# Layer-0 split between matrix-product blocks and gathered blocks, build order of the count matrices, and hand-over of the team `h1` buffer

A Trainium2 kernel in Tile, reviewed for correctness before it was run.

## The reference

~~~python
import numpy as np
import jax
import jax.numpy as jnp
def _softmax(x, axis=-1):
    return jax.nn.softmax(x, axis=axis)
def _gelu(x):
    return jax.nn.gelu(x, approximate=True)
def _silu(x):
    return jax.nn.silu(x)
def _sigmoid(x):
    return jax.nn.sigmoid(x)
def _layernorm(x, axis=-1, eps=1e-05):
    m = jnp.mean(x, axis=axis, keepdims=True)
    v = jnp.var(x, axis=axis, keepdims=True)
    return (x - m) / jnp.sqrt(v + eps)
def _scatter_add(tgt, idx, src, axis=0):
    return tgt.at[idx].add(src)
def _segment_sum(src, seg, n):
    return jax.ops.segment_sum(src, seg, n)
kernel_name = 'mk_gnn_preln_d1_gnn_r8_e49cb8'
def setup_inputs(seed: int=0):
    np.random.seed(seed)
    _w = jnp.asarray
    def _rec_inputs():
        import jax
        import jax.numpy as jnp
        _gk = jax.random.key(seed)
        x = -0.0003713 + 1 * jax.random.normal(jax.random.fold_in(_gk, 1), (6250, 256), jnp.float32)
        src = jax.random.randint(jax.random.fold_in(_gk, 2), (100000,), 0, 6250, jnp.int32)
        dst = jax.random.randint(jax.random.fold_in(_gk, 3), (100000,), 0, 6250, jnp.int32)
        _o = jnp.argsort(dst, stable=True)
        src = src[_o]
        dst = dst[_o]
        return (x, src, dst)
    x, src, dst = _rec_inputs()
    def _L0_gnn_setup():
        import jax, jax.numpy as jnp
        import numpy as np
        N = 6250
        E = 100000
        C = 256
        NOUT = 64
        NL = 4
        def _glorot(key, shape):
            fan_in, fan_out = (shape[-2], shape[-1])
            lim = np.sqrt(6.0 / (fan_in + fan_out)).astype(np.float32)
            return jax.random.uniform(key, shape, jnp.float32, -lim, lim)
        key = jax.random.key(seed)
        ks = jax.random.split(key, 16)
        inp = {'x': jax.random.normal(ks[0], (N, C), jnp.float32), 'src': jax.random.randint(ks[1], (E,), 0, N, jnp.int32), 'dst': jax.random.randint(ks[2], (E,), 0, N, jnp.int32), 'W1s': _glorot(ks[3], (NL - 1, C, C)), 'b1s': jax.random.normal(ks[4], (NL - 1, C), jnp.float32) * 0.01, 'W2s': _glorot(ks[5], (NL - 1, C, C)), 'b2s': jax.random.normal(ks[6], (NL - 1, C), jnp.float32) * 0.01, 'W3s': _glorot(ks[7], (NL - 1, C, C)), 'b3s': jax.random.normal(ks[8], (NL - 1, C), jnp.float32) * 0.01, 'cW1': _glorot(ks[9], (C, C)), 'cb1': jax.random.normal(ks[10], (C,), jnp.float32) * 0.01, 'cW2': _glorot(ks[11], (C, NOUT)), 'cb2': jax.random.normal(ks[12], (NOUT,), jnp.float32) * 0.01, 'cW3': _glorot(ks[13], (NOUT, C)), 'cb3': jax.random.normal(ks[14], (C,), jnp.float32) * 0.01}
        return inp
    _L0_gnn_all = _L0_gnn_setup()
    _L0_gnn_in = {k: v for k, v in _L0_gnn_all.items() if k in ('W1s', 'b1s', 'W2s', 'b2s', 'W3s', 'b3s', 'cW1', 'cb1', 'cW2', 'cb2', 'cW3', 'cb3')}
    del _L0_gnn_all
    return {'x': x, 'src': src, 'dst': dst, 'L0_gnn_W1s': _L0_gnn_in['W1s'], 'L0_gnn_b1s': _L0_gnn_in['b1s'], 'L0_gnn_W2s': _L0_gnn_in['W2s'], 'L0_gnn_b2s': _L0_gnn_in['b2s'], 'L0_gnn_W3s': _L0_gnn_in['W3s'], 'L0_gnn_b3s': _L0_gnn_in['b3s'], 'L0_gnn_cW1': _L0_gnn_in['cW1'], 'L0_gnn_cb1': _L0_gnn_in['cb1'], 'L0_gnn_cW2': _L0_gnn_in['cW2'], 'L0_gnn_cb2': _L0_gnn_in['cb2'], 'L0_gnn_cW3': _L0_gnn_in['cW3'], 'L0_gnn_cb3': _L0_gnn_in['cb3']}
def reference(x, src, dst, L0_gnn_W1s, L0_gnn_b1s, L0_gnn_W2s, L0_gnn_b2s, L0_gnn_W3s, L0_gnn_b3s, L0_gnn_cW1, L0_gnn_cb1, L0_gnn_cW2, L0_gnn_cb2, L0_gnn_cW3, L0_gnn_cb3):
    import jax
    import jax.numpy as jnp
    def _L0_gnn_ref(x, src, dst, W1s, b1s, W2s, b2s, W3s, b3s, cW1, cb1, cW2, cb2, cW3, cb3):
        import jax, jax.numpy as jnp
        import numpy as np
        N = 6250
        E = 100000
        C = 256
        NOUT = 64
        NL = 4
        def _glorot(key, shape):
            fan_in, fan_out = (shape[-2], shape[-1])
            lim = np.sqrt(6.0 / (fan_in + fan_out)).astype(np.float32)
            return jax.random.uniform(key, shape, jnp.float32, -lim, lim)
        def agg(h):
            return jax.ops.segment_sum(h[src], dst, num_segments=N)
        for l in range(NL - 1):
            h = x + agg(x)
            h = jax.nn.relu(h @ W1s[l] + b1s[l])
            h = jax.nn.relu(h @ W2s[l] + b2s[l])
            x = h @ W3s[l] + b3s[l]
        h = x + agg(x)
        h = jax.nn.relu(h @ cW1 + cb1)
        h = jax.nn.relu(h @ cW2 + cb2)
        return h @ cW3 + cb3
    h = jnp.maximum(_layernorm(x, axis=-1), 0.0)
    x = x + _L0_gnn_ref(h, src, dst, L0_gnn_W1s, L0_gnn_b1s, L0_gnn_W2s, L0_gnn_b2s, L0_gnn_W3s, L0_gnn_b3s, L0_gnn_cW1, L0_gnn_cb1, L0_gnn_cW2, L0_gnn_cb2, L0_gnn_cW3, L0_gnn_cb3)
    return x
_drawn_inputs = setup_inputs
def setup_inputs(seed=0):
    import zlib
    import numpy as np
    out = dict(_drawn_inputs(seed))
    spreads = {}
    factors = {'x': 36.531,
     'L0_gnn_b1s': 64.0,
     'L0_gnn_b2s': 39.015,
     'L0_gnn_b3s': 29.823,
     'L0_gnn_cb1': 200.0,
     'L0_gnn_cb2': 200.0,
     'L0_gnn_cb3': 200.0}
    for name, (base, spread) in spreads.items():
        noise = np.random.default_rng([zlib.crc32(name.encode()), seed]).standard_normal(out[name].shape)
        drawn = base * np.exp(spread * noise) if base else spread * noise
        out[name] = jnp.asarray(drawn.astype(out[name].dtype))
    for name, factor in factors.items():
        out[name] = (out[name] * factor).astype(out[name].dtype)
    return out
~~~

## The kernel before

This version passed the check below.

Parts that the change does not touch are left out, as marked.

~~~python
from contextlib import ExitStack
import concourse.bass as bass
import concourse.tile as tile
from concourse import mybir
from concourse.masks import make_identity
from concourse._compat import with_exitstack
F32 = mybir.dt.float32
I32 = mybir.dt.int32
U8 = mybir.dt.uint8
F32R = mybir.dt.float32r
BF16 = mybir.dt.bfloat16
AF = mybir.ActivationFunctionType
OP = mybir.AluOpType
PSUM = bass.MemoryType.PSUM
DRAM = bass.MemoryType.DRAM
P = 128
@with_exitstack
def any_edges(
    ctx: ExitStack,
    tc: tile.TileContext,
    x: bass.AP,
    src: bass.AP,
# ... lines 23 to 36 left out
):
    nc = tc.nc
    N, C = x.shape
    (E,) = src.shape
    NLAYER = W1s.shape[0]
    NOUT = cW2.shape[1]
    EPS = 1e-5
    KC = C // P
    NT = -(-N // P)
    LAST = N - (NT - 1) * P
    EC = -(-E // P)
    NB = NT + 1
    NTILE = (E + NT * (P - 1)) // P
    GR = 16
    NSLOT = -(-(NTILE + 1) // GR) * GR
    AHEAD = 8
    GN = 4
    groups = [(t, min(GN, NT - t)) for t in range(0, NT, GN)]
    const = ctx.enter_context(tc.tile_pool(name="const", bufs=1))
    dram = ctx.enter_context(tc.tile_pool(name="dram", bufs=1, space=DRAM))
    ident = const.tile([P, P], F32, name="ident")
    make_identity(nc, ident)
    iota_lo = const.tile([P, P], F32, name="iota_lo")
    nc.gpsimd.iota(iota_lo, pattern=[[1, P]], base=0, channel_multiplier=0,
                   allow_small_or_imprecise_dtypes=True)
    eps = const.tile([P, 1], F32, name="eps")
    nc.vector.memset(eps, EPS)
    zrow = const.tile([1, C], F32, name="zrow")
    nc.vector.memset(zrow, 0.0)
    acc = const.tile([P, NT * C], F32, name="acc")
    idx = const.tile([P, NSLOT], I32, name="idx")
    lo = const.tile([P, NSLOT], F32, name="lo")
    off = const.tile([1, NSLOT], I32, name="off")
    slots = dram.tile([P * NSLOT, 1], I32, name="slots")
    tables = [dram.tile([N + 1, C], F32, name=f"table{l}") for l in range(NLAYER + 1)]
# ... lines 72 to 83 left out
    def load_x(pool, t0, n):
        xt = pool.tile([P, GN, C], F32, name="xt", bufs=3)
# ... lines 86 to 90 left out
    def norm_relu(pool):
        for t0, n in groups:
            xt = load_x(pool, t0, n)
            for i in range(n):
                stats = pool.tile([P, nc.vector.BN_STATS_DIM], F32, name="stats")
                nc.vector.bn_stats(stats, xt[:, i, :])
                mv = pool.tile([P, nc.vector.BN_AGGR_DIM], F32, name="mv")
                nc.vector.bn_aggr(mv, stats)
                std = pool.tile([P, 1], F32, name="std")
                nc.scalar.activation(std, mv[:, 1:2], AF.Sqrt, bias=eps)
                rstd = pool.tile([P, 1], F32, name="rstd")
                nc.vector.reciprocal(rstd, std)
                h = pool.tile([P, C], F32, name="h")
# ... lines 104 to 107 left out
    with tc.tile_pool(name="prep", bufs=1) as prep, tc.tile_pool(
        name="norm", bufs=2
    ) as norm, tc.tile_pool(
        name="prep_ps", bufs=2, space=PSUM
    ) as pps, tc.tile_pool(name="prep_ps1", bufs=1, space=PSUM) as pps1:
        fill = prep.tile([P, NSLOT], I32, name="fill")
# ... lines 114 to 118 left out
        dst_i = prep.tile([P, EC], I32, name="dst_i")
        nc.vector.memset(dst_i, NT * P)
        src_i = prep.tile([P, EC], I32, name="src_i")
# ... lines 122 to 131 left out
        hi_i = prep.tile([P, EC], I32, name="hi_i")
        nc.vector.tensor_scalar(hi_i, dst_i, 7, None, op0=OP.arith_shift_right)
        hi = prep.tile([P, EC], F32, name="hi")
        nc.vector.tensor_copy(hi, hi_i)
        lo_i = prep.tile([P, EC], I32, name="lo_i")
        nc.vector.tensor_scalar(lo_i, dst_i, P - 1, None, op0=OP.bitwise_and)
        packed = prep.tile([P, EC], I32, name="packed")
        nc.vector.tensor_scalar(packed, src_i, 7, None, op0=OP.logical_shift_left)
        nc.vector.tensor_tensor(packed, packed, lo_i, OP.bitwise_or)
        ones = prep.tile([P, P], F32, name="ones")
        nc.vector.memset(ones, 1.0)
        ones_row = prep.tile([P, EC], F32, name="ones_row")
        nc.vector.memset(ones_row, 1.0)
        before_i = prep.tile([P, P], I32, name="before_i")
        nc.gpsimd.iota(before_i, pattern=[[1, P]], base=0, channel_multiplier=-1)
        before = prep.tile([P, P], F32, name="before")
        nc.vector.tensor_scalar(before, before_i, 0.0, None, op0=OP.is_gt)
        iota_t = prep.tile([P, NSLOT], F32, name="iota_t")
        nc.gpsimd.iota(iota_t, pattern=[[1, NSLOT]], base=0, channel_multiplier=0,
                       allow_small_or_imprecise_dtypes=True)
        eq = prep.tile([P, NB, EC], U8, name="eq")
        cnt = prep.tile([P, NB], F32, name="cnt")
# ... lines 154 to 156 left out
        tot = pps1.tile([P, NB], F32, name="tot")
        nc.tensor.matmul(tot, ones, cnt, start=True, stop=True)
        tiles_i = prep.tile([P, NB], I32, name="tiles_i")
        nc.vector.tensor_scalar(tiles_i, tot, float(P - 1), None, op0=OP.add)
        nc.vector.tensor_scalar(tiles_i, tiles_i, 7, None, op0=OP.arith_shift_right)
        tiles = prep.tile([P, NB], F32, name="tiles")
        nc.vector.tensor_copy(tiles, tiles_i)
        ends = prep.tile([P, NB], F32, name="ends")
        nc.vector.tensor_tensor_scan(ends, ones_row[:, :NB], tiles, 0.0, op0=OP.mult, op1=OP.add)
        base = prep.tile([P, NB], F32, name="base")
        nc.vector.tensor_sub(base, ends, tiles)
        nc.vector.tensor_scalar(base, base, float(P), -1.0, op0=OP.mult, op1=OP.add)
        prior = pps1.tile([P, NB], F32, name="prior")
        nc.tensor.matmul(prior, before, cnt, start=True, stop=True)
        nc.vector.tensor_add(base, base, prior)
        tot_t = pps1.tile([P, 1], F32, name="tot_t")
        nc.tensor.matmul(tot_t[:NB], cnt, ones[:, :1], start=True, stop=True)
        tt_i = prep.tile([P, 1], I32, name="tt_i")
        nc.vector.tensor_scalar(tt_i[:NB], tot_t[:NB], float(P - 1), None, op0=OP.add)
        nc.vector.tensor_scalar(tt_i[:NB], tt_i[:NB], 7, None, op0=OP.arith_shift_right)
        tt = prep.tile([P, 1], F32, name="tt")
        nc.vector.tensor_copy(tt[:NB], tt_i[:NB])
        start_t = pps1.tile([P, 1], F32, name="tot_t")
        nc.tensor.matmul(start_t[:NB], before[:NB, :NB], tt[:NB], start=True, stop=True)
        first = prep.tile([P, 1], F32, name="first")
        nc.vector.tensor_copy(first[:NB], start_t[:NB])
        begun = prep.tile([P, NSLOT], F32, name="begun")
        nc.vector.tensor_scalar(begun[:NT], iota_t[:NT], first[:NT, 0:1], None, op0=OP.is_ge)
        for s in range(0, NSLOT, 512):
            w = min(512, NSLOT - s)
            row = pps1.tile([1, 512], F32, name="row")
# ... lines 188 to 190 left out
        rank = prep.tile([P, EC], F32, name="rank")
        nc.vector.memset(rank, 0.0)
        for b in range(NB):
            run = pps.tile([P, EC], F32, name="run")
# ... lines 195 to 197 left out
        slot = prep.tile([P, EC], I32, name="slot")
        nc.vector.tensor_copy(slot, rank)
        lane = prep.tile([P, EC], I32, name="lane")
        nc.vector.tensor_scalar(lane, slot, P - 1, None, op0=OP.bitwise_and)
        nc.vector.tensor_scalar(slot, slot, 7, None, op0=OP.arith_shift_right)
        addr = prep.tile([P, EC], I32, name="addr")
# ... lines 204 to 216 left out
        held = prep.tile([P, NSLOT], I32, name="held")
        ld = nc.sync.dma_start(out=held, in_=slots.rearrange("(p t) one -> p (t one)", p=P))
        for st in scatters:
            tc.add_manual_dep(
# ... lines 221 to 225 left out
        held_lo = prep.tile([P, NSLOT], I32, name="held_lo")
        nc.vector.tensor_scalar(held_lo, held, P - 1, None, op0=OP.bitwise_and)
        nc.vector.tensor_copy(lo, held_lo)
    wpool = ctx.enter_context(tc.tile_pool(name="weights", bufs=1))
    def load_w(name, ap):
        k = ap.shape[0] // P
        w = wpool.tile([P, k, ap.shape[1]], F32, name=name)
        nc.scalar.dma_start(out=w, in_=ap.rearrange("(k p) n -> p k n", p=P))
        return w
    def load_b(name, ap):
        n = ap.shape[0]
        p = min(n, P)
        t = wpool.tile([p, n // p], F32, name=name)
# ... lines 239 to 241 left out
    def load_bcast(name, ap):
        t = wpool.tile([P, C], F32, name=name)
# ... lines 244 to 253 left out
    cw3 = wpool.tile([NOUT, C], F32, name="cw3")
# ... lines 255 to 257 left out
    work = ctx.enter_context(tc.tile_pool(name="work", bufs=2))
    gath = ctx.enter_context(tc.tile_pool(name="gath", bufs=24))
    hots = ctx.enter_context(tc.tile_pool(name="hots", bufs=AHEAD + 4))
    ps_e = ctx.enter_context(tc.tile_pool(name="ps_e", bufs=3, space=PSUM))
    ps_m = ctx.enter_context(tc.tile_pool(name="ps_m", bufs=5, space=PSUM))
    def aggregate(table):
        rows, hot, at = {}, {}, {}
        def ready(j):
            rows[j] = gath.tile([P, C], F32, name="rows")
# ... lines 267 to 270 left out
            hot[j] = hots.tile([P, P], F32, name="hot")
            nc.vector.tensor_scalar(hot[j], iota_lo, lo[:, j:j + 1], None, op0=OP.is_equal)
        with tc.manual_schedule(engines={mybir.EngineType.DVE}):
            for j in range(AHEAD):
                ready(j)
            for j in range(NTILE):
# ... lines 277 to 283 left out
                sums = ps_e.tile([P, C], F32, name="sums")
# ... lines 285 to 287 left out
    def dense(hin, k, w, b, m, width, name):
        mc = -(-m // P)
        mp = min(m, P)
        ht = work.tile([P, KC, GN * P], F32, name=name)
        for i in range(mc):
            ps = ps_m.tile([P, GN * P], F32, name="ps")
# ... lines 294 to 298 left out
    def mlp(weights, mid, table):
        w1, b1, w2, b2, w3, b3 = weights
        for t0, n in groups:
            width = n * P
            ht = work.tile([P, KC, GN * P], F32, name="ht")
            for c in range(KC):
                ps = ps_m.tile([P, GN * P], F32, name="ps")
# ... lines 306 to 311 left out
            if table is None:
# ... lines 313 to 315 left out
                o = work.tile([P, GN, C], F32, name="o")
            for i in range(0, n, 2):
                m = min(2, n - i)
                ps = ps_m.tile([P, 2, C], F32, name="ps")
# ... lines 320 to 362 left out
):
    nc = tc.nc
    N, C = x.shape
    (E,) = src.shape
    NLAYER = W1s.shape[0]
    NOUT = cW2.shape[1]
    EPS = 1e-5
    KC = C // P
    NT = -(-N // P)
    LAST = N - (NT - 1) * P
    GD = 4
    NSUB = 2 * NT
    GSUB = 64 // GD
    HW = NT * GD
    STEP = 64
    assert NT <= STEP and STEP * GD <= 256
    W = 512
    AHEAD = 3
    BATCH = 4
    Q = P // 4
    T = 17
    CUTS = ((3, 5), (7, 9), (11, 13), (0, T))
    ROUNDS = ((3, 1, -1, 0, 4, 2),)
    CH = 7
    assert NT % CH == 0
    EB = -(-E // P)
    NEAR = 10 * P
    EC = 892
    FULL = 112
    assert NSUB < P and FULL * EC < E <= FULL * EC + EC + 1
    gone = [(0, 4), (4, 4), (8, 4), (12, 4), (16, 4), (44, 4), (48, 1)]
    panels = [(20, 4), (24, 4), (28, 4), (32, 4), (36, 4), (40, 4), (44, 4)]
    solos = [[], [19], [19], [17, 18, 19]]
    stock = panels + [(b, 1) for b in max(solos, key=len)]
    place_of = {b + i: (p, i) for p, (b, n) in enumerate(stock) for i in range(n)}
    S0 = 2 * min(place_of)
    teams = [(18, 2), (20, 4), (24, 4), (28, 4), (32, 4), (36, 4), (40, 2), (42, 2)]
    made = [b + i for b, n in teams for i in range(n)]
    for i in range(panels[-1][1]):
        made.insert((4, 9, 14, 19)[i], panels[-1][0] + i)
    made.insert(25, 17)
    assert sorted(made) == sorted(place_of) and sum(gone[-3]) == panels[0][0] and gone[-2] == panels[-1] and all(n == gone[0][1] for _, n in gone[:-1]) and sorted(
        b + i for b, n in gone[:-2] + gone[-1:] + panels for i in range(n)) == list(range(NT))
    NQ = len(gone)
    PW = 4 * T
    left = [T * sum(n for _, n in gone[:q]) for q in range(NQ + 1)]
    const = ctx.enter_context(tc.tile_pool(name="const", bufs=1))
    dram = ctx.enter_context(tc.tile_pool(name="dram", bufs=1, space=DRAM))
    ps_g = ctx.enter_context(tc.tile_pool(name="ps_g", bufs=1, space=PSUM))
    ps_m = ctx.enter_context(tc.tile_pool(name="ps_m", bufs=2, space=PSUM))
    const.tile([P, 96], U8, name="align")
    XY = const.tile([P, NT, 2 * C], F32R, name="XY")
    ident = const.tile([P, P], F32, name="ident")
    clT = const.tile([P, 2, GSUB, NSUB - S0], BF16, name="clT")
    cT, loT = clT[:, 0], clT[:, 1]
    idx = const.tile([P, left[NQ]], I32, name="idx")
    rel = const.tile([P, left[NQ] // T, len(ROUNDS), len(ROUNDS[0]), P // Q], BF16, name="rel")
    colf = const.tile([P, P], F32, name="colf")
    cols = const.tile([P, HW], BF16, name="cols")
    lanes = const.tile([P, P], BF16, name="lanes")
    eps = const.tile([P, 1], F32, name="eps")
    wrong = const.tile([P, 5], F32, name="wrong")
    one = const.tile([P, 1], F32, name="one")
    amiss = const.tile([1, 1], F32, name="amiss")
    tables = [dram.tile([N, C], F32, name=f"table{l}") for l in range(NLAYER + 1)]
    w31d = [dram.tile([P, (KC + 1) * C], F32, name=f"w31_{l}") for l in range(NLAYER)]
    mats = [dram.tile([P, NT // CH, n, CH * P], U8, name=f"mat{p}") for p, (_, n) in enumerate(stock)]
# ... lines 430 to 440 left out
    def load_w(name, ap, pool, queue, **kw):
        k = ap.shape[0] // P
        w = pool.tile([P, k, ap.shape[1]], F32, name=name, **kw)
        queue.dma_start(out=w, in_=ap.rearrange("(k p) n -> p k n", p=P))
        return w
    def load_biases(pool):
        R = 3 * NLAYER + 2
        rows = pool.tile([R, C], F32, name="brows", bufs=1)
# ... lines 449 to 457 left out
        bias = const.tile([P, KC, R], F32, name="bias")
        def turn():
            ps = ps_m.tile([P, W], F32, name="ps")
# ... lines 461 to 468 left out
    def fused(pool, w3_aps, w1_aps):
# ... lines 470 to 475 left out
        for l in range(NLAYER):
            w1_next = right_of(l + 1)
            w3t = pool.tile([P, KC, C], F32, name="w3t", bufs=1)
            for k in range(KC):
                ps = ps_m.tile([P, W], F32, name="ps")
# ... lines 481 to 486 left out
            w = pool.tile([P, KC + 1, C], F32, name="w31", bufs=1)
            for i in range(KC + 1):
                ps = ps_m.tile([P, W], F32, name="ps")
# ... lines 490 to 499 left out
    def after(ins, reason, what=None):
        what = paced if what is None else what
        if what:
            tc.add_manual_dep(
# ... lines 504 to 516 left out
    def look(pool):
        firsts_i = pool.tile([1, EB], I32, name="near_i", bufs=1)
# ... lines 519 to 521 left out
        FAR = 1 << 20
        run = pool.tile([P, EC + 1], I32, name="run", bufs=1)
        nc.gpsimd.memset(run, FAR)
        yield
        low = pool.tile([P, 1], F32, name="low", bufs=1)
        nc.gpsimd.iota(low, pattern=[[0, 1]], base=0, channel_multiplier=64,
                       allow_small_or_imprecise_dtypes=True)
        ones = pool.tile([P, P], F32, name="ones", bufs=1)
        nc.vector.memset(ones, 1.0)
        edge = pool.tile([P, GSUB + 1], F32, name="edge", bufs=1)
# ... lines 532 to 537 left out
        firsts = pool.tile([1, EB], F32, name="near", bufs=1)
        nc.vector.tensor_copy(firsts, firsts_i)
        half = pool.tile([P, 2], F32, name="half", bufs=1)
        junk = pool.tile([P, NEAR], BF16, name="junk", bufs=1)
        cut_ps = []
        for h in range(2):
            e0, e1 = h * (EB // 2), EB // 2 if h == 0 else EB
            ps = ps_m.tile([P, W], F32, name="ps")
# ... lines 546 to 552 left out
        at = pool.tile([P, 1], F32, name="at_f", bufs=1)
# ... lines 554 to 556 left out
        at_i = pool.tile([P, 1], I32, name="at_i", bufs=1)
        nc.vector.tensor_copy(at_i[:NSUB], at[:NSUB])
        near_i = pool.tile([P, NEAR], I32, name="near_i", bufs=1)
# ... lines 560 to 568 left out
        place_i = pool.tile([P, NQ, PW], I32, name="hi", bufs=1)
        for q, (b, _) in enumerate(gone):
            nc.gpsimd.iota(place_i[:, q, :], pattern=[[1, PW]], base=T * b, channel_multiplier=0)
        halves = pool.tile([P, 3], I32, name="halves", bufs=1)
# ... lines 573 to 575 left out
        since_even = pool.tile([P, 4], F32, name="since", bufs=1)
# ... lines 577 to 581 left out
        node = pool.tile([P, GSUB], F32, name="node", bufs=1)
# ... lines 583 to 585 left out
        near = pool.tile([P, NEAR], F32, name="near", bufs=1)
        nc.vector.tensor_scalar(near[:NSUB], near_i[:NSUB], low[:NSUB, 0:1], None, op0=OP.subtract)
        less = pool.tile([P, GSUB + 1], F32, name="less", bufs=1)
        junk2 = near_i.bitcast(BF16)[:, :NEAR]
        first = pool.tile([P, GSUB + 1], F32, name="first", bufs=1)
        starts = pool.tile([NSUB, GSUB], I32, name="starts", bufs=1)
        wd = pool.tile([P, GSUB, P], I32, name="wd", bufs=1)
        ws = pool.tile([P, GSUB, P], I32, name="ws", bufs=1)
# ... lines 594 to 617 left out
        NV = 2 + len(CUTS)
        both = pool.tile([P, NV], F32, name="both", bufs=1)
        sel = pool.tile([P, NQ, PW], F32, name="f", bufs=1)
        some = pool.tile([P, NQ, PW], F32, name="rel", bufs=1)
# ... lines 622 to 638 left out
        ps = ps_m.tile([P, W], F32, name="ps")
# ... lines 640 to 643 left out
        spread = pool.tile([P, NQ, NV], F32, name="spread", bufs=1)
        nc.vector.tensor_copy(spread[:PW], ps[:PW, :NV * NQ].rearrange("p (q t) -> p q t", t=NV))
        part = pool.tile([P, NQ], F32, name="part", bufs=1)
# ... lines 647 to 651 left out
        skip = pool.tile([P, NQ], F32, name="skip", bufs=1)
        nc.vector.tensor_scalar(skip[:PW], part[:PW], float(E - P), None, op0=OP.min)
        from_i = pool.tile([P, NQ], I32, name="from_i", bufs=1)
        nc.vector.tensor_copy(from_i[:PW], skip[:PW])
        nc.vector.tensor_tensor(skip[:PW], part[:PW], skip[:PW], OP.subtract)
        base = pool.tile([P, NQ], F32, name="base", bufs=1)
        nc.vector.tensor_scalar(base[:PW], spread[:PW, :, 1], -1.0, None, op0=OP.add)
        gds = pool.tile([P, 2, NQ, P], I32, name="near_i", bufs=1)
# ... lines 660 to 664 left out
        H = GSUB // 4
        for q0 in range(0, GSUB, H):
            cut = slice(q0, q0 + H)
            ask(len(asks) - 2 * (GSUB - q0 - H) - 2 * NQ)
            r = pool.tile([P, H, P], F32, name="rel", bufs=1)
            f = pool.tile([P, H, P], F32, name="f", bufs=1)
            hi = pool.tile([P, H, P], I32, name="hi", bufs=1)
# ... lines 672 to 680 left out
            for t, o in ((r, cT), (f, loT)):
                for i in range(0, H, 4):
                    ps = ps_m.tile([P, W], F32, name="ps")
# ... lines 684 to 689 left out
        down = pool.tile([P, EC], BF16, name="junk", bufs=1)
# ... lines 691 to 693 left out
        size = pool.tile([P, GSUB], F32, name="size", bufs=1)
# ... lines 695 to 715 left out
        fd = pool.tile([P, NQ, P], F32, name="wd", bufs=1)
        fs = pool.tile([P, NQ, P], F32, name="near", bufs=1)
# ... lines 718 to 725 left out
        for t, o in ((fd, rel), (fs, idx)):
            ps = ps_m.tile([P, W], F32, name="ps")
# ... lines 728 to 739 left out
        still = ps_m.tile([P, W], F32, name="ps")
# ... lines 741 to 743 left out
    def verdict():
        bad = ps_m.tile([P, W], F32, name="ps")
# ... lines 746 to 750 left out
    def normed(pool, ps_t, ps_z):
        G, LEAD = 6, 4
        w1 = load_w("w1_0", W1s[0], pool, nc.scalar, bufs=1)
        each = {}
        rstd = pool.tile([P, NT], F32, name="rstd", bufs=1)
        shift = pool.tile([P, NT], F32, name="shift", bufs=1)
# ... lines 757 to 759 left out
        def load(t0):
            n = min(G, NT - t0)
            xs[t0] = pool.tile([P, G, C], F32, name="xs", bufs=4)
# ... lines 763 to 765 left out
        def moments(s):
            i0, n = pairs[s]
            t0 = i0 // G * G
            if i0 == t0:
                each[t0] = pool.tile([P, G, 6], F32, name="stats", bufs=2)
            for i in range(i0, i0 + n):
                nc.vector.bn_stats(each[t0][:, i - t0, :], xs[t0][:, i - t0, :])
            if (i0 + n) % G == 0 or i0 + n == NT:
                m = i0 + n - t0
                v = each.pop(t0)
                apart = pool.tile([P, G], F32, name="apart", bufs=1)
                both = pool.tile([P, G, 2], F32, name="pair", bufs=2)
# ... lines 778 to 782 left out
                std = pool.tile([P, G], F32, name="std", bufs=2)
# ... lines 784 to 791 left out
        def scale(s):
            i0, n = pairs[s]
            h[s] = pool.tile([P, 2, C], F32, name="h", bufs=2)
# ... lines 795 to 797 left out
        def turn(s):
            n = pairs[s][1]
            hs = h.pop(s)
            pt = ps_t.tile([P, W], F32, name="agg")
# ... lines 802 to 805 left out
            ht[s] = pool.tile([P, KC, 2 * P], F32, name="ht", bufs=2)
            nc.scalar.copy(ht[s][:, :, :n * P],
                           pt.rearrange("p (c n) -> p c n", c=KC)[:, :, :n * P])
        def times(s):
            n = pairs[s][1]
            t = ht.pop(s)
            zp[s] = ps_z.tile([P, W], F32, name="bp")
# ... lines 813 to 817 left out
        def out(s):
            i0, n = pairs[s]
            if s % 2 == 0:
                zs[s] = pool.tile([P, 4, C], F32, name="zs", bufs=3)
# ... lines 822 to 862 left out
    with tc.manual_schedule():
        with tc.tile_pool(name="prep", bufs=2) as prep, tc.tile_pool(
            name="ps_t", bufs=2, space=PSUM
        ) as ps_t, tc.tile_pool(name="ps_z", bufs=2, space=PSUM) as ps_z:
# ... lines 867 to 884 left out
            STAGES = (*range(16), 17, *range(17, 28))
# ... lines 886 to 895 left out
        work = ctx.enter_context(tc.tile_pool(name="work", bufs=1))
        mat, counts = {}, {}
        weights = {}
        def load_weights(l):
            w2 = load_w("w2", W2s[l] if l < NLAYER else cW2, work, nc.sync)
            if l < NLAYER:
                w3 = work.tile([P, KC + 1, C], F32, name="w3")
# ... lines 903 to 916 left out
        def pair(hots, k):
            if k < len(batches):
                s = batches[k][0]
                pairs[s] = hots.tile([P, 2, GSUB, 2], BF16, name="pairs", bufs=3)
# ... lines 921 to 927 left out
        def low_hot(hots, k):
            if k < len(batches):
                s, q0 = batches[k]
                lo = hots.tile([P, BATCH, P], BF16, name="lo", bufs=2)
                one_hot(lo, lanes, pairs[s][:, 1, q0:q0 + BATCH, :], P)
                hot[k] = [lo]
        def high_hot(hots, k):
            if k < len(batches):
                s, q0 = batches[k]
                hi = hots.tile([P, BATCH, HW], BF16, name="hi", bufs=2)
                one_hot(hi, cols, pairs[s][:, 0, q0:q0 + BATCH, :], HW)
                hot[k].append(hi)
        def build(hots, ats, ps_b):
# ... lines 941 to 946 left out
            for k, (s, q0) in enumerate(batches):
                b, half = divmod(s, 2)
                if half == 0 and q0 == 0:
                    at = counts[b] = ats.tile([P, NT, P], U8, name="at", bufs=3)
# ... lines 951 to 953 left out
                for q in range(0, BATCH, 2):
                    bp = ps_b.tile([P, W], F32, name="bp")
# ... lines 956 to 977 left out
        CHUNKS = [0, 1, 3, 4, 5, 6, 2]
        assert 4 // panels[0][1] == 1 and sorted(CHUNKS) == [*range(NT // CH)]
        fetched = [0]
        def fetch(l, p):
# ... lines 982 to 987 left out
            at = pool.tile([P, 4, CH * P], U8, name="at", bufs=bufs)
# ... lines 989 to 992 left out
        due, jobs, now, free = [], [], [0], [0]
        def later(n, fn):
            due.append((now[0] + n, fn))
        def job(first, last, fn):
            jobs.append((now[0] + first, now[0] + last, fn))
        queue, lock = [], [0]
        def step(visit):
            g = queue[0]
            rush = any(o["hurry"] for o in queue)
            first, last = g["first"], g["last"]
            if rush:
                first = min(first, g["since"] + 3)
            if now[0] < max(first, free[0]) or not (visit or last <= now[0] or rush):
                return
            g["steps"].pop(0)()
            lock[0] = now[0] + (1 if g["hurry"] else 2)
            free[0] = now[0] + (2 if g["hurry"] else 3 if rush else 4)
            g["since"] = now[0]
            if g["steps"]:
# ... lines 1012 to 1014 left out
        def tick(layer):
# ... lines 1016 to 1021 left out
            for task in list(jobs):
                first, last, fn = task
                if max(first, lock[0]) <= now[0] and (visit or last <= now[0]):
                    jobs.remove(task)
                    fn()
            if queue:
                step(visit)
        used, kept, wanted, lent = set(), set(), [], [0, 0]
        BACK = 3
        fresh = set()
        def split(l, j, m, z):
            fresh.update((l + 1, k) for k in range(j, j + m))
            nc.scalar.copy(XY[:, j:j + m, :C], z[:, :m, :])
            later(1, lambda: nc.vector.tensor_tensor(XY[:, j:j + m, C:], z[:, :m, :],
                                                     XY[:, j:j + m, :C].bitcast(F32), OP.subtract))
        def reload(l, j):
            if (l, j) in used and (l, j) in kept and l < NLAYER:
                wanted.append((l, j))
                bring()
        def bring():
            while wanted:
                l, j = wanted[0]
                if lent[0] < BACK:
                    z, of = work.tile([P, 1, C], F32, name="back", bufs=BACK), 0
                elif late is not None and l == 0 and lent[1] < BACK:
                    z, of = late.tile([P, 2, C], F32, name="xt", bufs=BACK)[:, :1, :], 1
                else:
                    return
                wanted.pop(0)
                lent[of] += 1
                if j == NT - 1 and LAST < P:
                    nc.vector.memset(z, 0.0)
                rows_io(tables[l + 1], j, 1, z, True)
                def back(l=l, j=j, z=z, of=of):
                    split(l, j, 1, z)
                    later(1, lambda: given(of))
                later(5, back)
        def given(of):
            lent[of] -= 1
            bring()
        inputs = {}
        def bring_inputs(b0, n):
            assert layers[NLAYER].sent == len(layers[NLAYER].order)
            assert layers[NLAYER].done == layers[NLAYER].n
            inputs[b0] = [gath.tile([P, C], F32, name="rows") for _ in range(n)]
            for i, t in enumerate(inputs[b0]):
                rows_io(x, b0 + i, 1, t[:, None, :], True)
        def mlp(l, b0, n, h1, hurry, far):
            w = n * P
            end = l == NLAYER
            mid = NOUT if end else C
            mp = min(mid, P)
            soon = 1 if hurry else 2
            twin = end and n % 2 == 0
            h2 = []
            def second(i):
                if i == 0:
                    h2.append(work.tile([P, KC, W], F32, name="h2"))
                ps = ps_m.tile([P, W], F32, name="ps")
                if twin:
                    v = w // 2
                    for c in range(KC):
                        for h in range(2):
                            mm = nc.tensor.matmul(ps[h * mp:(h + 1) * mp, :v], weights[l][0][:, c, :],
                                                  h1[:, c, h * v:(h + 1) * v], start=(c == 0),
                                                  stop=(c == KC - 1))
                        passed(v * FULL32, mm)
# ... lines 1089 to 1097 left out
            def halves():
                m, w3 = n // 2, weights[l][1]
                pss = [ps_m.tile([P, W], F32, name="ps") for _ in range(2)]
# ... lines 1101 to 1109 left out
            def given_out(i, m, ps):
# ... lines 1111 to 1115 left out
                else:
                    xt = late.tile([P, 2, C], F32, name="xt", bufs=3)
                    if b0 + i + m == NT and LAST < P:
                        nc.vector.memset(xt[:, m - 1, :], 0.0)
                    rows_io(x, b0 + i, m, xt, True)
                    xs = [xt[:, :m, :]]
                    nc.vector.tensor_tensor(xt[:, :m, :], xt[:, :m, :],
                                            w3[1][:, None, :].to_broadcast([P, m, C]), OP.add)
                v = ps[:, :m * C].rearrange("p (q c) -> p q c", c=C)
                z = work.tile([P, 2, C], F32, name="zz", bufs=3)
                def add():
                    each = m // len(xs)
                    for q, t in enumerate(xs):
                        o = slice(q * each, (q + 1) * each)
                        t = t if each == m else t[:, None, :]
                        nc.vector.tensor_tensor(z[:, o, :], v[:, o, :], t, OP.add)
                later(soon, add)
                later(soon + 1, lambda: rows_io(out, b0 + i, m, z, False))
            def third(i):
                m = min(2, n - i)
                w3 = weights[l][1]
                ps = ps_m.tile([P, W], F32, name="ps")
# ... lines 1138 to 1147 left out
                if end:
                    given_out(i, m, ps)
                    return
                v = ps[:, :m * C].rearrange("p (q c) -> p q c", c=C)
                z = work.tile([P, 2, C], F32, name="zz", bufs=3)
                later(soon, lambda: nc.vector.tensor_tensor(
                    z[:, :m, :], v, w3[:, KC:, :].to_broadcast([P, m, C]), OP.add))
                def store():
                    rows_io(tables[l + 1], b0 + i, m, z, False)
                    blocks = range(b0 + i, b0 + i + m)
                    kept.update((l, j) for j in blocks)
                    if all((l, j) in used for j in blocks):
                        split(l, b0 + i, m, z)
                    else:
                        for j in blocks:
                            reload(l, j)
                    if sum(1 for k, _ in kept if k == l) == NT:
                        layers[l + 1].begin()
                        later(1, lambda: load_weights(l + 1))
                later(2 * soon - 1, store)
            def seconds():
                passed(BURST)
                for i in range(-(-mid // P)):
                    second(i)
            def thirds():
                passed(BURST)
                if twin:
                    halves()
                    return
                for i in range(0, n, 2):
                    third(i)
            wait = 1 if hurry else far - 2
            queue.append(dict(steps=[seconds, thirds], since=now[0], first=now[0] + wait,
                              last=now[0] + wait + (0 if hurry else SPAN),
                              far=2 if hurry else far, hurry=hurry))
        class Gathered:
            def __init__(self, l):
                self.l, self.sent, self.done = l, 0, 0
                self.first, self.rest, self.turns = None, 0, []
                b0, n0 = teams[0] if l == 0 else panels[-1]
                others = solos[l] + [b0 + i for i in range(n0)]
                self.blocks = [(b, n if l or b != gone[-3][0] else n - teams[0][1], i,
                                left[q] + i * T)
                               for q, (b, n) in enumerate(gone) for i in range(n)
                               if b + i not in others]
                self.alone = {b + i for b, n, i, _ in self.blocks}
                self.visits = [(g, rounds) for g in range(len(self.blocks)) for rounds in ROUNDS]
# ... lines 1195 to 1201 left out
            def tiles(rounds):
                return sorted({c + 4 * m for c in rounds for m in range(P // Q) if c + 4 * m >= 0})
            def meets(self):
                if self.first is None or self.done == self.n or now[0] < self.rest:
                    return False
                return now[0] >= ends[self.l] + LATE[self.l] or clock[0] >= self.first + (
                    self.upto[self.done + 1] - self.upto[1]) * self.pace
            def begin(self):
# ... lines 1210 to 1214 left out
            def flow(self):
                if self.first is not None:
                    self.send(int((clock[0] - self.first + self.lead) / self.pace) + 1)
            def send(self, upto):
                while self.sent < min(upto, len(self.order)):
                    g, k = self.order[self.sent]
                    t = gath.tile([P, C], F32, name="rows")
# ... lines 1222 to 1236 left out
            def one_hots(self, v):
# ... lines 1238 to 1242 left out
                self.hot = work.tile(shape, F32, name="hot")
# ... lines 1244 to 1274 left out
            def finish(self, b, n, g, sums):
                u = work.tile([P, C], F32, name="u", bufs=2)
# ... lines 1277 to 1289 left out
            def closed(self, b, n, g):
                if g % 2 or g == n - 1:
                    us, self.us = self.us, []
                    def turn():
                        if g < 2:
                            self.h1 = work.tile([P, KC, W], F32, name="h1", bufs=2)
# ... lines 1296 to 1307 left out
        def turned(l, us, h1, g):
            pt = ps_m.tile([P, KC, 2 * P], F32, name="ps")
# ... lines 1310 to 1317 left out
        EARLY = 8
        PRE = (GSUB + EARLY) // 2
# ... lines 1320 to 1336 left out
        sums = ps_g.tile([P, W], F32, name="sums")
        MARGIN = 6.0
        TAIL = [16.0] + [-5.0] * (NLAYER - 1) + [-3.0]
        LATE = [-8] + [10] * (NLAYER - 1) + [-5]
        COLS, FULL32, TURN, VISIT, BUILD, BURST = 0.457e-3, 1.68e-3, 0.4, 3.0, 0.2, 0.3
        clock = [0.0]
        FAR, SPAN = 7, 6
# ... lines 1344 to 1365 left out
        def prepare(u):
            while ready[0] < min(u, len(units)):
# ... lines 1368 to 1370 left out
                a = rings.tile([P, W], F32R, name="a")
# ... lines 1372 to 1374 left out
                if l == 0:
                    for i, b in enumerate(p):
                        assert made.index(b) < built[0] // GSUB
                        nc.scalar.copy(
                            a[:, i * m * P:(i + 1) * m * P].rearrange("p (j d) -> p j d", j=m),
                            counts[b][:, j:j + m, :])
                    if runs[k + 1][0] and j == 0:
                        fetch(*runs[k + 1])
                    continue
                n = stock[p][1]
                each = CH * (4 // n)
                if j % each == 0:
                    while len(mat.get((l, p), ())) < min(NT, j + 3 * CH):
                        fetch(l, p)
                    if j >= NT - 2 * each and k + 1 < len(runs):
                        fetch(*runs[k + 1])
                o = a[:, :n * m * P].rearrange("p (i d) -> p i d", i=n)
# ... lines 1392 to 1394 left out
        def free_of(k):
            return k < 0 or ready[0] - PRE >= cast_by.get(made[k], 0)
        def product_by_node(l, bs, ps_a, us, beside):
            begun.setdefault(l, clock[0])
            aggs = [ps_a.tile([P, W], F32, name="agg") for _ in bs]
            for j0, m in solo_parts if l else node_parts[pieces.index(bs)]:
                at = now[0]
                tick(open_one(l))
                open_one(l).advance()
                if beside is not None:
                    goal = min(goals[at - PRE], built[0] + 3)
                    while built[0] < goal and free_of(built[0] // GSUB - 3):
                        next(beside)
                        built[0] += 1
                prepare(at + 1 + (AHEAD if l == 0 else AHEAD + 2))
                a = ring.pop(at)
                for j in range(j0, j0 + m):
                    assert l == 0 or (l, j) in fresh
                    for i, agg in enumerate(aggs):
# ... lines 1414 to 1416 left out
                        passed(W * COLS, mm)
                    if l == 0 and bs == pieces[-1]:
                        seen(l, j)
            def halves():
                for u, agg in zip(us, aggs):
                    nc.scalar.copy(u, agg[:, :C])
            def whole():
                for u, agg in zip(us, aggs):
                    nc.vector.tensor_tensor(u, u, agg[:, C:], OP.add)
            later(1, halves)
            later(2, whole)
        def seen(l, j):
            used.add((l, j, 1))
            if (l, j, 0) in used or j not in layers[l].alone:
                used.add((l, j))
                reload(l, j)
        def product_of_team(b0, n, ps_a, beside, hurry):
            us, h1 = [], []
            def turn(i, two):
                if not h1:
                    h1.append(work.tile([P, KC, W], F32, name="h1", bufs=2) if hurry else
                              ats.tile([P, KC, W], F32, name="h1", bufs=1))
                turned(0, two, h1[0], i)
                if i == n - 1:
                    mlp(0, b0, n, h1[0], hurry, FAR)
            for i in range(n):
                us.append(spare[:, i * C:(i + 1) * C] if hurry else
                          ats.tile([P, C], F32, name="un", bufs=4))
                if not hurry:
                    product_by_node(0, (b0 + i,), ps_a, us[i:], beside)
                elif i == n - 1:
                    product_by_node(0, pieces[-1], ps_a, us, beside)
                if i % 2 or i == n - 1:
                    two = us[i - i % 2:i + 1]
                    if hurry:
                        def soon(i=i, two=two):
                            if now[0] < lock[0] or sum(len(g["steps"]) == 2 for g in queue) > 1:
                                later(1, soon)
                            else:
                                turn(i, two)
                        later(3, soon)
                    else:
                        job(FAR - 2, FAR - 2 + SPAN, lambda i=i, two=two: turn(i, two))
        def product(l, p, ps_a):
            b0, n = stock[p]
            if n == 1:
                k = solos[l][::-1].index(b0)
                u = alone[l, b0] = late.tile([P, C], F32, name="us", bufs=1) if (
                    k == 1) else spare[:, 3 * (k // 2) * C:(3 * (k // 2) + 1) * C]
                return product_by_node(l, (b0,), ps_a, [u], None)
            last = len(panels) - 1
            w = n * P
            begun.setdefault(l, clock[0])
            agg = [ps_a.tile([P, W], F32, name="agg") for _ in range(KC)]
            for at, j in enumerate(c * CH + i for c in CHUNKS for i in range(CH)):
                u = now[0]
                tick(open_one(l))
                open_one(l).advance()
                if l == NLAYER and p == last and at == NT - 3:
                    bring_inputs(b0, n)
                prepare(u + 1 + AHEAD + 2)
                a = ring.pop(u)
                assert (l, j) in fresh, (l, j, now[0], ends[l - 1], [k for k in range(NT) if (l, k) not in fresh], len(queue), layers[l - 1].done)
                for c in range(KC):
                    for half in range(2):
                        o = half * C + c * P
                        mm = nc.tensor.matmul(agg[c][:, :w], XY[:, j, o:o + P], a[:, :w],
                                              start=(at == 0 and half == 0),
                                              stop=(at == NT - 1 and half == 1))
                    passed(2 * w * COLS, mm)
                if p == last:
                    seen(l, j)
            h1 = work.tile([P, KC, W], F32, name="h1", bufs=2)
            hurry = p == last
            for c in range(KC):
                if hurry and c:
                    nc.vector.tensor_scalar(h1[:, c, :w], agg[c][:, :w], b1[l][:, c:c + 1], 0.0,
                                            op0=OP.add, op1=OP.max)
# ... lines 1495 to 1506 left out
        ahead = ctx.enter_context(tc.tile_pool(name="ahead", bufs=1))
        with tc.tile_pool(name="hots", bufs=1) as hots, tc.tile_pool(
            name="ats", bufs=1
        ) as ats, tc.tile_pool(name="rings", bufs=AHEAD + 2) as rings, tc.tile_pool(
            name="gath", bufs=24
        ) as gath, tc.tile_pool(
            name="ps_a", bufs=2, space=PSUM
        ) as ps_a, tc.tile_pool(name="ps_b", bufs=3, space=PSUM) as ps_b:
            begun = {0: clock[0]}
            rings.tile([P, 192], U8, name="align", bufs=1)
# ... lines 1517 to 1529 left out
        chunks = ctx.enter_context(tc.tile_pool(name="chunks", bufs=1))
        late = ctx.enter_context(tc.tile_pool(name="late", bufs=1))
        rings = ctx.enter_context(tc.tile_pool(name="rings2", bufs=AHEAD + 5))
        gath = ctx.enter_context(tc.tile_pool(name="gath2", bufs=27))
        ps_a = ctx.enter_context(tc.tile_pool(name="ps_a2", bufs=4, space=PSUM))
# ... lines 1535 to 1560 left out
):
    nc = tc.nc
    keep = ctx.enter_context(tc.tile_pool(name="keep", bufs=1))
    good = keep.tile([1, 1], I32, name="good")
# ... lines 1565 to 1569 left out
_INS = ['x', 'src', 'dst', 'L0_gnn_W1s', 'L0_gnn_b1s', 'L0_gnn_W2s', 'L0_gnn_b2s', 'L0_gnn_W3s',
        'L0_gnn_b3s', 'L0_gnn_cW1', 'L0_gnn_cb1', 'L0_gnn_cW2', 'L0_gnn_cb2', 'L0_gnn_cW3',
        'L0_gnn_cb3']
_OUT = ((6250, 256), 'float32')
def kernel(**inputs):
# ... lines 1575 to 1579 left out
    for name in _INS:
        a = _np.ascontiguousarray(inputs[name])
        arrays[f"in_{name}_dram"] = a
        args.append(nc.dram_tensor(f"in_{name}_dram", a.shape, mybir.dt.from_np(a.dtype), kind="ExternalInput").ap())
    shape, dtype = _OUT
    args.append(nc.dram_tensor("out_0_dram", shape, mybir.dt.from_np(_np.dtype(dtype)), kind="ExternalOutput").ap())
# ... lines 1586 to 1590 left out
~~~

## The change

Block 18 moves from the first layer-0 team to the gathered group 16–18, so the first layer costs the TensorE one block product less. The build order `made` is respaced, and block 18's count matrix is still built for the last layer, like that of block 17. Because group timing shifts, a `held` set makes a team delay its first transpose until the previous team's `seconds` has consumed the single-buffered `h1`.

~~~diff
--- before.py
+++ after.py
@@ -395,12 +395,13 @@
     solos = [[], [19], [19], [17, 18, 19]]
     stock = panels + [(b, 1) for b in max(solos, key=len)]
     place_of = {b + i: (p, i) for p, (b, n) in enumerate(stock) for i in range(n)}
     S0 = 2 * min(place_of)
-    teams = [(18, 2), (20, 4), (24, 4), (28, 4), (32, 4), (36, 4), (40, 2), (42, 2)]
+    teams = [(19, 1), (20, 4), (24, 4), (28, 4), (32, 4), (36, 4), (40, 2), (42, 2)]
     made = [b + i for b, n in teams for i in range(n)]
     for i in range(panels[-1][1]):
-        made.insert((4, 9, 14, 19)[i], panels[-1][0] + i)
+        made.insert((4, 8, 12, 17)[i], panels[-1][0] + i)
+    made.insert(21, 18)
     made.insert(25, 17)
     assert sorted(made) == sorted(place_of) and sum(gone[-3]) == panels[0][0] and gone[-2] == panels[-1] and all(n == gone[0][1] for _, n in gone[:-1]) and sorted(
         b + i for b, n in gone[:-2] + gone[-1:] + panels for i in range(n)) == list(range(NT))
     NQ = len(gone)
@@ -1026,8 +1027,9 @@
                     fn()
             if queue:
                 step(visit)
         used, kept, wanted, lent = set(), set(), [], [0, 0]
+        held = set()
         BACK = 3
         fresh = set()
         def split(l, j, m, z):
             fresh.update((l + 1, k) for k in range(j, j + m))
@@ -1166,8 +1168,10 @@
                         later(1, lambda: load_weights(l + 1))
                 later(2 * soon - 1, store)
             def seconds():
                 passed(BURST)
+                if l == 0:
+                    held.discard(b0)
                 for i in range(-(-mid // P)):
                     second(i)
             def thirds():
                 passed(BURST)
@@ -1432,9 +1436,14 @@
                 reload(l, j)
         def product_of_team(b0, n, ps_a, beside, hurry):
             us, h1 = [], []
             def turn(i, two):
+                if not hurry and not h1 and held:
+                    later(1, lambda: turn(i, two))
+                    return
                 if not h1:
+                    if not hurry:
+                        held.add(b0)
                     h1.append(work.tile([P, KC, W], F32, name="h1", bufs=2) if hurry else
                               ats.tile([P, KC, W], F32, name="h1", bufs=1))
                 turned(0, two, h1[0], i)
                 if i == n - 1:
~~~

## The check

The check is the build for the chip, then a run in the instruction-level simulator with its race detector on. The run must end, and the outputs must be finite and agree with the reference within bounds. The ways it can end:

A. it passes
B. a data race: two accesses to the same memory (SBUF, PSUM or DRAM) that nothing orders, a PSUM bank conflict among them
C. a semaphore race: a wait that different increments can meet, or an increment or clear that is not ordered with a wait and can change what the wait sees
D. deadlock or hang: instructions wait on each other for ever, whether the build finds the cycle, the simulator stops, or the run times out
E. NaN or inf turns up in an output or on the way
F. wrong values: finite, but they differ from the reference by more than the check allows
G. a read of memory that was never written or still holds another tile's data, or an access out of bounds
H. the build refuses the kernel: no space, an operand or instruction that the hardware rules do not allow, or a check of the builder such as low-precision accumulation
I. the chip stops the program with an error

## The review, before the run

**Block bookkeeping.** `teams` now covers 19..43, which is 25 blocks. `made` adds 44–47, 18 and 17, giving 31 blocks, and `sorted(made) == sorted(place_of)` holds for 17..47. `S0` stays 34. For layer 0, `others` is `[19]`, so block 18 is gathered. The group at `gone[-3] = (16, 4)` gets `n - teams[0][1] = 3`. Block 18 already had gather indices for layers 1 and 2, so `idx` and `rel` cover it.

**Groups of 3 and 1.** In `closed`, g=1 turns two blocks and g=2 is `n-1`, which turns one into the same `h1`. `third` runs with m=2 and then m=1. Team `(19, 1)` has i=0, `two = us[0:1]`, and `mlp` with w=128, as block 48 already does. Safe, assuming the unshown column offset in `turned` follows g.

**Build order against the three `at` slots.** `made` runs 19 20 21 22 44 23 24 25 45 26 27 28 46 29 30 31 32 47 33 34 35 18 36 37 38 17 39..43. A single-block product takes about 13 units.
- Building 36 (index 22) waits for 34 (index 19) to be cast, then has about 13 ticks at up to 3 steps each for its 16 steps.
- No two blocks that were not cast are adjacent, so `free_of` cannot wedge.
- About 1.6 steps per tick meets each need: 29 needs 224 steps by tick 127 (about 227 available), and 39 needs 432 by 257 (about 435).
- The margin is thin, and `goals` is not shown. A miss would trip `assert made.index(b) < built[0] // GSUB`.

**`un`, four slots.** Block 24 reuses block 20's slot about 39 ticks after block 21 ends. The turn of (20, 21) is due 5–11 ticks after that end. A deferral would have to reach nearly 30 ticks to hurt.

**`h1` in `ats`, one slot.** `turn` writes it and the matmuls in `seconds` read it. `held.add(b0)` comes at the first write and `held.discard(b0)` at the start of `seconds`, whose matmuls are issued in that call. The names match, because `mlp(0, b0, ...)` passes the same b0. A gathered group's discard is harmless. A later turn of the same team skips the guard, because `h1` is non-empty. Two deferred turns of one team resolve in either order. Without the guard, a queue backlog would put a write ahead of the reads it must wait for.

**Least trusted: the retry.** `later(1, lambda: turn(i, two))` does not look at `lock`, while jobs and the hurry path's `soon` both do.
- If `seconds` runs at tick t, it takes both `ps_m` banks, and by `soon = 2` their evacuation is apparently issued at t+2.
- The retry fires at t+1 and its transposes need a third `ps_m` tile, so TensorE waits there for evacuations not yet issued.
- This closes a cycle only if the engine doing those evacuations is first given work needing a TensorE result behind the transposes. Examples are an immediate copy of `pt`, or a count-matrix copy from the same tick.
- If `turned` defers its copy, as `halves` and `whole` do, the evacuations precede it. Casts in `prepare` use ring slots that earlier units released. Then TensorE only stalls.

**Pool end.** Team (40, 2) must finish with `ats` before the pool closes. The last piece lasts about 25 ticks. Its turn is due at 5–11 and its `seconds` at about 10–22, as before. A long deferral would spill, but the spacing makes that unlikely.

**Layer 1 freshness.** Blocks 16–18 are stored well before layer 0 ends, and 14–20 lie in the chunk read last. `seen` now requires `(0, 18, 0)`, because 18 is in `alone`; the gather supplies it as for the others.

**Numerics and initialisation.** Block 18 uses the gather path that its neighbours already pass with. No new buffer is read before it is written.

A 0.56, B 0.02, C 0.01, D 0.26, E 0.01, F 0.02, G 0.03, H 0.08, I 0.01

Forecast: A

## The result

The version deadlocked.

~~~text
DeadlockException: Deadlock detected!
Tile ps_5256 (needed by I-5257, InstMatmult from kernel.py::1316) is waiting for a slot of tag 'ps' (without tag= or offset=, a tile's tag is its name) of pool 'ps_m' (bufs=2); all of that tag's slots are held by ps_5182, ps_5189.
If the tiles on a line above must be live at the same time, raise bufs= for their tag or give some of them another tag.
  line 1595, in kernel: with tile.TileContext(nc) as tc:
~~~

## The repair

A later version passed the same check. Against the failing version:

~~~diff
--- before.py
+++ after.py
@@ -1432,19 +1432,19 @@
         def seen(l, j):
             used.add((l, j, 1))
             if (l, j, 0) in used or j not in layers[l].alone:
                 used.add((l, j))
                 reload(l, j)
         def product_of_team(b0, n, ps_a, beside, hurry):
             us, h1 = [], []
             def turn(i, two):
                 if not hurry and not h1 and held:
-                    later(1, lambda: turn(i, two))
+                    job(1, 1, lambda: turn(i, two))
                     return
                 if not h1:
                     if not hurry:
                         held.add(b0)
                     h1.append(work.tile([P, KC, W], F32, name="h1", bufs=2) if hurry else
                               ats.tile([P, KC, W], F32, name="h1", bufs=1))
                 turned(0, two, h1[0], i)
                 if i == n - 1:
                     mlp(0, b0, n, h1[0], hurry, FAR)
~~~

## Why

**The fault.** In `product_of_team`, a `turn` that finds `held` non-empty puts itself back with `later(1, lambda: turn(i, two))`. `later` stores only a tick number with the function. The other printed routes for a team's `turn` respect `lock`: a job runs only when `max(first, lock[0]) <= now[0]`, and the hurry path's `soon` tests `now[0] < lock[0]`.

**What the lock protects.** In layer 0, `mid` is 256, so `seconds` calls `second` twice. Each call takes a `ps` tile from `ps_m`, which is declared with `bufs=2`, so both slots are taken. For a team that does not hurry, `soon` is 2, and `step` sets `lock[0] = now[0] + 2` after running the step. The lock therefore lasts as long as the delay `soon` that the MLP uses before it reads a result, as `later(soon, ...)` shows in `third`.

**The order of events.**
- Only `held.discard(b0)` at the start of `seconds` empties `held`, and `seconds` is run by `step`, the last action of `tick`.
- Say that is tick t. `lock[0]` becomes t+2.
- A deferred `turn` has been putting itself back every tick, so its next call is always at t+1, inside the lock.
- A deferral behind such a team can therefore only end one tick too early.
- At t+1, `turn` calls `turned`, which asks for a third `ps` tile with `pt = ps_m.tile([P, KC, 2 * P], F32, name="ps")`.

**The message.** The diff adds four lines above `turned`, so its `pt` tile stands at line 1313 of the failing version. Line 1316, the waiter, is therefore inside `turned`. The holders `ps_5182` and `ps_5189` carry lower numbers than `ps_5256` and come first in code order. They fit the two tiles of `seconds`, though the message does not name their lines.

The matmul I-5257 waits for a holder to be released, and that needs the read of the holder, which, if `second` uses the delay `soon` as `third` does, the code issues at about t+2, after I-5257. Everything here stands under `tc.manual_schedule()`, so that later read cannot be assumed to move ahead of work placed before it.

**The closing edge.** At least two kinds of work can stand before the read on its engine while needing TensorE past I-5257. One is a copy out of `pt`. The other is the copies of `bp` made by `next(beside)` in the same trip. The lines that issue both are left out, and the evidence does not settle which work it is, or whether the written order alone is enough. It also does not settle which team was deferred.

**The repair.** It changes one line: `job(1, 1, lambda: turn(i, two))`. At t+1 the job fails `max(first, lock[0]) <= now[0]`. From t+2 it can run, because `last` has passed and no visit is needed. The jobs loop stands near the end of `tick`; the handling of `due` falls in left-out lines that, by their place, come before it, so the reads due at t+2 would be issued first.

This cures the order and does not silence the check. `ps_m` still has two slots, and the repaired version passed.

The `held` set, `held.add(b0)`, `held.discard(b0)`, the new `teams` and the new `made` all stay in the repaired version. They are not the fault, though the guard is what makes deferral possible. Whether the new spacing would have failed without the guard was not run.

## On a chip

The build refuses the kernel, so no program reaches a chip. If the same order were issued with semaphores it should hang and not merely be slow, because the Trainium skill's page "Debugging Trainium Hangs" lists an unsatisfiable set of semaphore waits as a cause of hangs; this was not run.

## The review in hindsight

The review found the place and the tick arithmetic: "The retry fires at t+1 and its transposes need a third `ps_m` tile". It named it least trusted and still forecast A with D at 0.26.

The forecast of A leaned on "If `turned` defers its copy, as `halves` and `whole` do, the evacuations precede it. ... Then TensorE only stalls." The deferral of that copy was a condition with an analogy behind it, and the line of the copy is left out. The nearer printed analogue, `turn` in `normed`, issues `nc.scalar.copy` directly after its transposes.

The review had also listed "a count-matrix copy from the same tick", then cleared only the casts in `prepare`. The builds run by `next(beside)` after `tick` in the same trip stayed open.

The review had the tick of the retry right, but did not add that the printed lines make a retry inside the lock certain for any deferral behind a team: `held` empties only inside `seconds`, `step` then sets the lock two ticks ahead, and the retry comes one tick later. The tests of `lock[0]` in the jobs loop and in `soon` showed that a `turn` was not meant to run in that window. An open cycle on a path that always breaks the kernel's own rule deserved D.

## What to carry to other kernels

When a change adds a retry or deferral to a hand-written schedule, check that the retry passes through every gate the first attempt passed through. Work out the tick at which the awaited condition clears and what that same event has just locked: a retry released by the event can land right behind it, while the slots that the event took are still held. For a pool with two slots, place the third request and the reads that free the first two in code order. If the reads come later, look for any work between them on the reading engine that needs the engine which is waiting.
